# A change to a kernel

A Trainium2 kernel in raw Bass. Each change is traced through the code before it is run; then its result is given, and at the end why.

## The inputs

From the reference program:

~~~python
kernel_name = 'mk_cond_resid_d1_seqx_r2_6b83ad'
~~~

The reference program's inputs, by name, type and shape:

~~~text
x: float32 [16, 512, 512]
itok_BxS_0_999: int32 [16, 512]
itok_BxS_0_4: int32 [16, 512]
cond_512: float32 [16, 256]
cond_64: float32 [16, 64]
fside_Bx32_0: float32 [16, 32]
mask_BxS_ik0: int32 [16, 512]
L0_cond_pw_g: float32 [500, 512]
L0_cond_pw_b: float32 [500, 512]
L0_cond_cp_g: float32 [5, 512]
L0_cond_cp_b: float32 [5, 512]
L0_cond_tm_g: float32 [5, 512]
L0_cond_tm_b: float32 [5, 512]
L0_cond_ms_g: float32 [3, 512]
L0_cond_ms_b: float32 [3, 512]
L0_cond_mem_W1: float32 [256, 512]
L0_cond_mem_b1: float32 [512]
L0_cond_mem_W2: float32 [512, 512]
L0_cond_mem_b2: float32 [512]
L0_cond_mem_g: float32 [512]
L0_cond_mem_be: float32 [512]
L0_cond_noi_W1: float32 [64, 512]
L0_cond_noi_b1: float32 [512]
L0_cond_noi_W2: float32 [512, 512]
L0_cond_noi_b2: float32 [512]
L0_cond_noi_g: float32 [512]
L0_cond_noi_be: float32 [512]
L0_cond_res_W1: float32 [32, 512]
L0_cond_res_b1: float32 [512]
L0_cond_res_W2: float32 [512, 512]
L0_cond_res_b2: float32 [512]
L0_cond_res_g: float32 [512]
L0_cond_res_be: float32 [512]
L0_cond_int_W1: float32 [3072, 512]
L0_cond_int_b1: float32 [512]
L0_cond_int_W2: float32 [512, 512]
L0_cond_int_b2: float32 [512]
L0_cond_int_g: float32 [512]
L0_cond_int_be: float32 [512]
L0_cond_aw: float32 [6]
~~~

## The kernel

This version passes the check below. Parts that the changes do not touch are left out, as marked.

~~~python
from contextlib import ExitStack
import numpy as np
import concourse.bass as bass
from concourse import mybir
from concourse.alu_op_type import AluOpType as ALU
BATCHES, TOKENS, D = 16, 512, 512
P = 128
TT = TOKENS // P
FT = D // P
KT = 4 * FT
PAIRS = KT // 2
SLOTS = 4
STAGE = 6
EPS = 1e-5
NETS = 3
NR = NETS * 32
ORDER = [("x", f) for f in range(FT)]
for _f in range(FT):
    ORDER += [("t", _f), ("s", _f)]
# ... lines 20 to 25 stand in the diff
    ACT = mybir.ActivationFunctionType
# ... lines 27 to 30 left out
    with ExitStack() as ctx:
        def sb(name, shape, dt=f32):
            return ctx.enter_context(nc.sbuf_tensor(name, shape, dt))
        def sem(name):
            return ctx.enter_context(nc.semaphore(name))
# ... lines 36 to 38 left out
        xc = sb("xc", [P, FT, TOKENS])
        stats_bc = sb("stats_bc", [P, P, 2, TT])
        r_sb = sb("r_sb", [P, TT, D])
        cat_hi = sb("cat_hi", [P, SLOTS, 2, TOKENS], f32r)
        with ExitStack() as before:
            v_ring = before.enter_context(nc.sbuf_tensor("v_ring", [P, SLOTS, 2, TOKENS], f32))
        cat_lo = sb("cat_lo", [P, SLOTS, 2, TOKENS], f32r)
        with ExitStack() as prologue:
            def scratch(name, shape, dt=f32):
                return prologue.enter_context(nc.sbuf_tensor(name, shape, dt))
# ... lines 49 to 57 left out
        w1_hi = sb("w1_hi", [P, KT, D], f32r)
        with ExitStack() as before:
            w1_raw = before.enter_context(nc.sbuf_tensor("w1_raw", [P, KT, D], f32))
        w1_lo = sb("w1_lo", [P, KT, D], f32r)
        with ExitStack() as before:
            keep = before.enter_context(nc.sbuf_tensor("keep", [P, NETS * FT, D], f32))
# ... lines 64 to 67 left out
        class_tab = sb("class_tab", [P, 2, D], f32r)
        with ExitStack() as before:
            net_b2 = before.enter_context(nc.sbuf_tensor("net_b2", [NR, D], f32))
        class_bias = sb("class_bias", [P, D], f32r)
        onehot = sb("onehot", [P, TOKENS], f32r)
        scaled = sb("scaled", [P, TOKENS], f32r)
        ids_sb = sb("ids_sb", [P, TOKENS], i32)
# ... lines 75 to 77 left out
        row_ids = sb("row_ids", [P, BATCHES * 2 * TT], i32)
# ... lines 79 to 84 left out
        xmv = sb("xmv", [P, TT, 2])
        xve = sb("xve", [P, TT])
        xrs = sb("xrs", [P, TT])
        x_pack = sb("x_pack", [P, 2, 2, TT])
        split = sb("split", [P, 2, TT])
# ... lines 90 to 98 left out
        net_g = sb("net_g", [NR, D])
        nst = sb("nst", [P, 6])
        nmv = sb("nmv", [P, 2])
        nrs = sb("nrs", [P, 2])
        def part(name, *dims):
            at, n = small_at[name]
            v = small_sb[:, at:at + n]
# ... lines 106 to 112 stand in the diff
        hid_ps = ctx.enter_context(nc.psum_tensor("hid_ps", [P, FT, D], f32))
        made_ps = ctx.enter_context(nc.psum_tensor("made_ps", [P, 2, TOKENS], f32))
        o_ps = ctx.enter_context(nc.psum_tensor("o_ps", [P, 2, D], f32))
        last_ps = [made_ps[:, 0, :], made_ps[:, 1, :], o_ps[:, 0, :], o_ps[:, 1, :]]
        mean_on, dev_on = v_ring[:, 3, 1, :], [cat_lo[:, 2, i, :] for i in range(2)]
        sel_all, sel_dev = v_ring[:, 3, 0, 2 * P:3 * P], [cat_lo[:, 3, 0, i * P:(i + 1) * P] for i in range(2)]
        dev_ps, mean_ps = o_ps[:, 0, :], o_ps[:, 1, :]
        small_in = sem("small_in")
        rows_bc_in = sem("rows_bc_in")
        row_ids_in = sem("row_ids_in")
        net_rows_in = sem("net_rows_in")
# ... lines 124 to 129 stand in the diff
        dve_used = sem("dve_used")
# ... lines 131 to 136 left out
        dve_chain = sem("dve_chain")
        sum_begun = sem("sum_begun")
        sum_done = sem("sum_done")
        sum_hi_done = sem("sum_hi_done")
        sum_lo_done = sem("sum_lo_done")
        tab_hi_done = sem("tab_hi_done")
# ... lines 143 to 149 stand in the diff
        net_rs = sem("net_rs")
        m_rows = sem("m_rows")
        net_turned = sem("net_turned")
        mT_ready = sem("mT_ready")
        batch_summed = sem("batch_summed")
        batch_rows = sem("batch_rows")
        batch_turned = sem("batch_turned")
# ... lines 157 to 162 stand in the diff
        stored = [sem(f"stored{t}") for t in range(TT)]
# ... lines 164 to 169 left out
        xrs_done = sem("xrs_done")
# ... lines 171 to 179 stand in the diff
        yrs_done = sem("yrs_done")
# ... lines 181 to 183 left out
        xaggr = sem("xaggr")
        x_lo_done = sem("x_lo_done")
        centred = sem("centred")
        onehot_ready = sem("onehot_ready")
        scaled_ready = sem("scaled_ready")
# ... lines 189 to 202 left out
        x_hi_done = sem("x_hi_done")
# ... lines 204 to 209 left out
        used = sem("used")
# ... lines 211 to 222 left out
        tiles = []
        def add(tensor, row, rows=P):
# ... lines 225 to 227 left out
        NET = [add(W1s[0], c * P) for c in range(2)] + [add(W1s[n], 0, W1s[n].shape[0]) for n in (1, 2)]
        NETW2 = [add(W2s[n], k * P) for k in range(FT) for n in range(NETS)]
        W2 = [add(int_W2, k * P) for k in range(FT)]
        PE_TILES = NET + NETW2
# ... lines 232 to 234 left out
        def count(order, n):
            return order.index(n) + 1
# ... lines 237 to 245 left out
        def slot(n):
            return n % SLOTS
        block = ctx.enter_context(nc.Block())
        @block.sync
        def _(sp):
            def load_x(b):
                wait(sp, ymul, TT * b)
                sp.dma_start(x_sb[:, :, :], x_v[b]).then_inc(x_in, 16)
            def load_ids(b):
                wait(sp, onehot_ready, b)
                wait(sp, scaled_ready, b)
                sp.dma_start(ids_sb[:, :], ids[b]).then_inc(ids_in, 16)
# ... lines 258 to 265 stand in the diff
                wait(sp, centred, FT * b)
                wait(sp, scaled_ready, b)
                for v in range(2):
                    sp.dma_start(stats_bc[64 * v:64 * v + 64, :, :, :].rearrange("q p s t -> q (p s t)"),
# ... lines 270 to 274 left out
            def stage_load(n):
                src, rows_in_tile = tiles[n]
                if n >= STAGE:
                    released(sp, n - STAGE)
                sp.dma_start(stage[n % STAGE][0:rows_in_tile, :], src).then_inc(stage_in[n % STAGE], 16)
            def mod_load(i):
                kind, f = ORDER[i]
# ... lines 282 to 304 stand in the diff
            stage_load(NETW2[1])
            for i, v in enumerate((net_b2[:, :], net_g[:, :], net_be)):
                sp.dma_start(v, net_vecs[:, i, :]).then_inc(net_rows_in, 16)
# ... lines 308 to 344 left out
        def _(pool):
            def rstd(stat_sem, stat_count, ve, ve_sem, rs, rs_sem, mv, cols, nth):
                pool.wait_ge(stat_sem, stat_count)
                pool.tensor_tensor(ve[:, cols], mv[:, cols, 1], eps_col[:, cols], ALU.add).then_inc(ve_sem, 1)
                pool.wait_ge(ve_sem, nth)
# ... lines 350 to 371 stand in the diff
                    wait(pool, rows_in[t], 16 * b)
                pool.nop(nofuse=True)
                pool.tensor_copy(path_now[:, :], row_ids[:, bass.ds(b * 2 * TT, TT)]).then_inc(path_ready, 1)
# ... lines 375 to 399 left out
            def add_x(b, t):
# ... lines 401 to 415 stand in the diff
            pool.memset(eps_col[:, :], EPS).then_inc(half_ready, 1)
            pool.memset(split_by[:, :], 4097.0).then_inc(half_ready, 1)
            pool.memset(net_hidT[:, :, :], 0.0).then_inc(cols_cleared, 1)
            pool.memset(mT[:, :, :], 0.0).then_inc(cols_cleared, 1)
# ... lines 420 to 439 stand in the diff
            for t in range(TT):
# ... lines 441 to 443 left out
            for t in range(TT):
# ... lines 445 to 452 stand in the diff
                    gather(b + 1, 1)
# ... lines 454 to 494 left out
            pool.tensor_tensor(scaled[32:33, :], b2_bc[32:33, :], scaled[32:33, :].bitcast(f32),
                               ALU.subtract).then_inc(b2_ready, 1)
            pool.wait_ge(b2_ready, 1)
            for t in range(TT):
                out_rstd(BATCHES - 1, t)
# ... lines 500 to 506 stand in the diff
                act.activation(w1_hi[:, k, :], w1_raw[:, k, :], ACT.Copy).then_inc(sum_hi_done, 1)
            def w_high(i):
                j = SOURCE[ORDER[i][0]]
                act.wait_ge(mod_in[i - FT], 16)
                act.activation(w1_hi[:, i, :], w1_raw[:, i, :], ACT.Copy, scale=w_mix[:, j:j + 1]).then_inc(act_used, 1)
            def w2_high(k):
                if k == 0:
# ... lines 514 to 527 stand in the diff
                act.wait_ge(v_done, FT * b + j + 1)
                act.activation(cat_hi[:, slot(TS0 + j), :, :], v_ring[:, slot(TS0 + j), :, :], ACT.Copy).then_inc(ts_hi_done, 1)
            def h_high(b, i):
                act.wait_ge(filled, 6 * b + FT + i + 1)
                act.wait_ge(used, 6 * b + 3 + i)
                act.activation(cat_hi[:, slot(H0 + i), :, :], made_ps[:, :, :], ACT.Copy).then_inc(h_hi_done, 1)
# ... lines 534 to 537 left out
            def hidden(b, h):
                act.wait_ge(hid_done, FT * b + h + 1)
                wait(act, second_done, TT * b)
                act.activation(z_sb[:, h, :], hid_ps[:, h, :], ACT.Silu,
                               bias=batch_bias[:, h, bass.ds(b, 1)]).then_inc(z_done, 1)
# ... lines 543 to 587 stand in the diff
                for h in range(FT):
# ... lines 589 to 620 left out
        def _(dve):
            def link(ins):
                links[0] += 1
                ins.then_inc(dve_chain, 1)
                dve.wait_ge(dve_chain, links[0])
            def x_stats(b, t):
                if t == 0:
                    dve.wait_ge(x_in, 16 * (b + 1))
                dve.bn_stats(xst[:, t, :], x_sb[:, t, :]).then_inc(xstat, 1)
                dve.wait_ge(xstat, TT * b + t + 1)
                dve.nop(nofuse=True)
                dve.bn_aggr(xmv[:, t, :], xst[:, t, :]).then_inc(xaggr, 1)
# ... lines 633 to 639 left out
            def centre(b):
                dve.wait_ge(x_lo_done, 2 * (b + 1))
                stats_here(b)
                mean = stats_bc[:, :, 0, :].rearrange("q p t -> q t p").unsqueeze(1).to_broadcast([P, FT, TT, P])
                v = xc[:, :, :].rearrange("q f (t p) -> q f t p", t=TT)
                dve.tensor_tensor(v, v, mean, ALU.subtract).then_inc(centred, FT)
            def centre_tile(f):
# ... lines 647 to 652 stand in the diff
                    dve.wait_ge(biased, FT - 1)
                    dve.wait_ge(hid_done, 1)
# ... lines 655 to 665 stand in the diff
                                         ids_sb[:, :].rearrange("q (t p) -> q t p", t=TT), cls_val[:, 0:1],
                                         stats_bc[:, :, 1, :].rearrange("q p t -> q t p"),
                                         ALU.is_equal, ALU.mult).then_inc(scaled_ready, 1)
            def ts_mult(b, j):
                dve.wait_ge(filled, 6 * b + j + 1)
                if j == 0 or (isinstance(b, int) and b == 0):
                    dve.wait_ge(centred, FT * b + (j + 1 if isinstance(b, int) and b == 0 else FT))
                if j < 2:
                    wait(dve, hid_done, FT * b)
                else:
                    dve.wait_ge(used, 6 * b + j - 1)
                dve.tensor_tensor(v_ring[:, slot(TS0 + j), :, :], made_ps[:, :, :],
                                  xc[:, j:j + 1, :].to_broadcast([P, 2, TOKENS]), ALU.mult).then_inc(v_done, 1)
            def ts_low(b, j):
                dve.wait_ge(ts_hi_done, FT * b + j + 1)
                dve.tensor_tensor(cat_lo[:, slot(TS0 + j), :, :], v_ring[:, slot(TS0 + j), :, :],
                                  cat_hi[:, slot(TS0 + j), :, :].bitcast(f32), ALU.subtract).then_inc(ts_lo_done, 1)
            def h_low(b, i):
                dve.wait_ge(h_hi_done, 2 * b + i + 1)
                dve.tensor_tensor(cat_lo[:, slot(H0 + i), :, :], made_ps[:, :, :],
                                  cat_hi[:, slot(H0 + i), :, :].bitcast(f32), ALU.subtract).then_inc(h_lo_done, 1)
# ... lines 687 to 692 left out
            def y_add(b, t):
                n = TT * b + t + 1
                dve.wait_ge(ymul, n)
                dve.scalar_tensor_tensor(y_sb[:, t, :], y_sb[:, t, :], xrs[:, t:t + 1], pw_rows[:, t, D:2 * D],
                                         ALU.mult, ALU.add).then_inc(yadd, 1)
                dve.wait_ge(yadd, n)
                dve.bn_stats(yst[:, t, :], y_sb[:, t, :]).then_inc(ystat, 1)
                dve.wait_ge(ystat, n)
                dve.nop(nofuse=True)
                dve.bn_aggr(ymv[:, t, :], yst[:, t, :]).then_inc(yaggr, 1)
            def y_norm(b, t):
                n = TT * b + t + 1
                dve.wait_ge(yaggr, n)
                dve.wait_ge(class_rows_in[t], 16 * (b + 1))
                dve.scalar_tensor_tensor(y_sb[:, t, :], y_sb[:, t, :], ymv[:, t, 0:1], pw_rows[:, t, 0:D],
                                         ALU.subtract, ALU.mult).then_inc(yscaled, 1)
# ... lines 709 to 751 left out
            def out_sum(b, t):
# ... lines 753 to 756 left out
                dve.scalar_tensor_tensor(r_sb[:, t, :], o_sb[:, t % 2, :], frs[:, t:t + 1], be_bc,
                                         ALU.mult, ALU.add).then_inc(out_ready, 1)
# ... lines 759 to 783 stand in the diff
                    dve.wait_ge(sum_done, 2 * k + j)
            def w_low(i):
                n, j = MOD[i - FT], SOURCE[ORDER[i][0]]
                dve.wait_ge(act_used, count(ACT_TILES, n))
                dve.scalar_tensor_tensor(w1_lo[:, i, :], w1_raw[:, i, :], w_mix[:, j:j + 1],
                                         w1_hi[:, i, :].bitcast(f32), ALU.mult, ALU.subtract).then_inc(dve_used, 1)
            def w2_low(k):
                n = W2[k]
                dve.wait_ge(act_used, count(ACT_TILES, n))
                dve.tensor_tensor(w2_lo[:, k, :], stage[n % STAGE], w2_hi[:, k, :].bitcast(f32),
                                  ALU.subtract).then_inc(dve_used, 1)
            def class_columns():
# ... lines 796 to 800 left out
                for cols, at, shift in groups:
                    for base in (HI, AGAIN):
                        dve.tensor_copy(cols[:, :, base + at:base + at + 5], shift).then_inc(cols_ready, 1)
                dve.wait_ge(cols_ready, 6)
                for cols, at, shift in groups:
                    dve.tensor_tensor(cols[:, :, LO + at:LO + at + 5], shift,
# ... lines 807 to 814 stand in the diff
            def nets_stats():
                dve.wait_ge(pe_used, count(PE_TILES, NETW2[-1]))
                dve.wait_ge(net_rows_in, 16 * 3)
                link(dve.tensor_tensor(net_h[:, :], o_ps[0:NR, 0, :], net_b2[:, :], ALU.add))
                link(dve.bn_stats(nst[0:NR, :], net_h[:, :]))
# ... lines 820 to 829 stand in the diff
                for n in range(NETS):
# ... lines 831 to 839 stand in the diff
                    dve.tensor_scalar(batch_bias[:, h, :], o_ps[:, 0, h * BATCHES:(h + 1) * BATCHES],
                                      ib1_cols[:, h:h + 1], None, ALU.add).then_inc(batch_bias_ready, 1)
            links = [0]
            dve.wait_ge(small_in, 16)
# ... lines 844 to 846 left out
            link(dve.reduce_sum(w_tmp[:, 2:3], w_mix, AX.X))
            link(dve.reciprocal(w_tmp[:, 3:4], w_tmp[:, 2:3]))
            dve.tensor_scalar(w_mix, w_mix, w_tmp[:, 3:4], None, ALU.mult).then_inc(mix_ready, 1)
# ... lines 850 to 877 stand in the diff
                y_mul(0, 0)
                y_mul(0, 1)
                ts_mult(0, 2)
                y_mul(0, 2)
                y_mul(0, 3)
                ts_low(0, 2)
# ... lines 884 to 926 stand in the diff
                y_add(b, 2)
                ts_low(b, 1)
                y_add(b, 3)
                y_norm(b, 2)
# ... lines 931 to 977 left out
# ... lines 978 to 995 stand in the diff
                pe.wait_ge(dve_used, count(DVE_TILES, MOD[i]))
                pe.matmul(o_ps[:, 1, :], class_cols[:, i, :], w1_hi[:, FT + i, :], start=(i == 0), stop=False)
                ins = pe.matmul(o_ps[:, 1, :], class_cols[:, i, :], w1_lo[:, FT + i, :], start=False, stop=(i == MODS - 1))
# ... lines 999 to 1029 left out
            def fill(b, j):
                if j == 0:
                    wait(pe, h_lo_done, 2 * b)
                    pe.wait_ge(scaled_ready, b + 1)
                    if isinstance(b, int) and b == 0:
                        pe.wait_ge(tables_ready, 1)
                else:
                    pe.wait_ge(v_done, FT * b + j)
                for i in range(2):
                    ins = pe.matmul(made_ps[:, i, :], class_tab[:, i, j * P:(j + 1) * P], scaled[:, :],
                                    start=True, stop=True)
                ins.then_inc(filled, 1)
# ... lines 1042 to 1052 left out
            def first_part(k, h, start=False, stop=False):
                hi, lo = cat_hi[:, slot(k // 2), k % 2, :], cat_lo[:, slot(k // 2), k % 2, :]
                cols = slice(h * P, (h + 1) * P)
                acc = hid_ps[:, h, :]
                pe.matmul(acc, w1_hi[:, k, cols], hi, start=start, stop=False)
                pe.matmul(acc, w1_hi[:, k, cols], lo, start=False, stop=False)
                return pe.matmul(acc, w1_lo[:, k, cols], hi, start=False, stop=stop)
# ... lines 1060 to 1066 left out
            def pair(b, n):
                pair_ready(b, n)
                for k in (2 * n, 2 * n + 1):
                    if isinstance(b, int) and b == 0:
                        pe.wait_ge(dve_used, count(DVE_TILES, MOD[k - FT]))
                    for h in range(FT):
                        ins = first_part(k, h)
                ins.then_inc(used, 1)
            def first_pair(b):
                pair_ready(b, 0)
                pe.wait_ge(onehot_ready, b + 1)
                for h in range(FT):
                    pe.wait_ge(z_done, FT * (b - 1) + h + 1)
                    bias(h, start=True)
# ... lines 1081 to 1103 stand in the diff
                for h in range(FT):
                    ins = first_part(2 * n + half, h)
                if half:
                    ins.then_inc(used, 1)
# ... lines 1108 to 1123 left out
            def second(b, t):
# ... lines 1125 to 1131 left out
                for k in range(FT):
                    pe.matmul(acc, hid_hi[:, k, cols], w2_hi[:, k, :], start=(k == 0), stop=False)
                    pe.matmul(acc, hid_lo[:, k, cols], w2_hi[:, k, :], start=False, stop=False)
                    ins = pe.matmul(acc, hid_hi[:, k, cols], w2_lo[:, k, :], start=False, stop=(k == FT - 1))
                ins.then_inc(second_done, 1)
            def last_second(t):
# ... lines 1138 to 1143 left out
                for k in range(FT):
# ... lines 1145 to 1148 left out
# ... lines 1149 to 1160 stand in the diff
                    nets_output(i)
                fill(0, 3)
# ... lines 1163 to 1180 left out
            def chunk(b, last=False):
# ... lines 1182 to 1203 left out
                    last_pairs(b, h)
# ... lines 1205 to 1211 stand in the diff
                chunk(i + 2)
            chunk(BATCHES - 1, last=True)
_NETS = ["mem", "noi", "res"]
def kernel(**inputs):
# ... lines 1216 to 1229 left out
    def cols(v):
        return v.reshape(FT, P).T
    def turned(tab):
        t = tab.T.reshape(FT, P, -1).transpose(1, 0, 2)
# ... lines 1234 to 1241 stand in the diff
            n = len(cond(name))
            class_of[at:at + n, 0] = np.arange(n)
    fold = np.zeros((P, BATCHES), np.float32)
    net_vecs = np.zeros((NETS, 32, 3, D), np.float32)
# ... lines 1246 to 1248 left out
    pieces = dict(
# ... lines 1250 to 1254 left out
        sT=np.concatenate([features_first(given(n)) for n in ("cond_512", "cond_64", "fside_Bx32_0")], axis=1),
        shifts=np.concatenate([turned(cond(n)) for n in ("tm_b", "ms_b", "cp_b")], axis=1),
        fold=fold,
    )
    small_at, at = {}, 0
# ... lines 1260 to 1267 left out
        xT=put("xT", xs.reshape(BATCHES, P, TT, FT, P).transpose(0, 4, 3, 2, 1).reshape(BATCHES, P, FT * TOKENS)),
        ids=put("ids", np.where((np.arange(P) % 32 < SCL)[:, None], by_column(cls), by_column(scl))),
        pid=put("pid", np.stack([pathway.reshape(BATCHES, P, TT), cls.reshape(BATCHES, P, TT)], axis=2)
                .transpose(1, 0, 2, 3).reshape(P, BATCHES * 2 * TT)),
        cp=put("cp", cond("cp_g")),
        small=put("small", np.concatenate(list(pieces.values()), axis=1)), small_at=small_at,
        tm_g=put("tm_g", cond("tm_g")), ms_g=put("ms_g", cond("ms_g")),
# ... lines 1275 to 1279 left out
        int_W1=put("int_W1", cond("int_W1")), int_W2=put("int_W2", cond("int_W2")),
# ... lines 1281 to 1285 left out
~~~

## The check

Each version is built for the chip and then run in the instruction-level simulator with its race detector on. The run must end, and the outputs must be finite and agree with the reference within bounds. A version can fail by a data race, a semaphore race, a deadlock, NaN or inf, wrong values, a read of memory that it has not written, or a refusal by the build. The simulator fills memory that was never written with NaN and refuses most reads of bytes that still belong to an earlier tile.

## Change 1, to the kernel above

~~~diff
--- before.py
+++ after.py
@@ -20,6 +20,7 @@
 ORDER += [("h", f) for f in range(FT)]
 MODS = KT - FT
 TS0, H0 = 2, 6
+WARM = (18, 4)
 HI, LO, AGAIN, SCL = 0, 32, 64, 16
 def build(nc, x, xT, ids, pid, small, small_at, tm_g, ms_g, rows, net_vecs, pw, cp, W1s, W2s, int_W1, int_W2, out):
     f32, f32r, i32 = mybir.dt.float32, mybir.dt.float32r, mybir.dt.int32
@@ -106,7 +107,7 @@
             return v.rearrange("p (a b) -> p a b", b=dims[0]) if dims else v
         w_mix, ident, cls_val = part("aw"), part("identity"), part("class_of")
         b1_cols, ib1_cols = part("b1T"), part("ib1T")
-        sT, shifts, fold = part("sT", BATCHES), part("shifts", 5), part("fold")
+        sT, shifts, fold = part("sT", 32), part("shifts", 5), part("fold")
         stage = [r_sb[:, 0, :], r_sb[:, 1, :], stage_more[:, 0, :], stage_more[:, 1, :], r_sb[:, 2, :], r_sb[:, 3, :]]
         tab_raw = y_sb[:, 2:4, :]
         net_be = rows_bc[0:NR, 2, :]
@@ -124,6 +125,7 @@
         table_in = sem("table_in")
         tab_cleared = sem("tab_cleared")
         sum_in = [sem(f"sum_in{k}") for k in range(FT)]
+        sum_more_in = [sem(f"sum_more_in{k}") for k in range(FT)]
         stage_in = [sem(f"stage_in{i}") for i in range(STAGE)]
         mod_in = [sem(f"mod_in{k}") for k in range(FT, KT)]
         pe_used = sem("pe_used")
@@ -143,7 +145,10 @@
         tables_ready = sem("tables_ready")
         cols_ready = sem("cols_ready")
         class_summed = sem("class_summed")
+        class_bias_hi = sem("class_bias_hi")
         class_bias_ready = sem("class_bias_ready")
+        net_hid_rows = sem("net_hid_rows")
+        net_hid_turned = sem("net_hid_turned")
         net_silu = sem("net_silu")
         net_stats = sem("net_stats")
         net_ve = sem("net_ve")
@@ -157,6 +162,7 @@
         batch_bias_ready = sem("batch_bias_ready")
         x_in = sem("x_in")
         xT_in = sem("xT_in")
+        xT_half_in = sem("xT_half_in")
         ids_in = sem("ids_in")
         stats_out = sem("stats_out")
         stats_in = [sem(f"stats_in{i}") for i in range(2)]
@@ -171,9 +177,9 @@
         xsplit = sem("xsplit")
         x_packed = sem("x_packed")
         sel_ready = sem("sel_ready")
-        first_split = sem("first_split")
         mean_diag = sem("mean_diag")
         dev_diag = sem("dev_diag")
+        rest_diag = sem("rest_diag")
         mean_spread = sem("mean_spread")
         dev_spread = sem("dev_spread")
         yve_done = sem("yve_done")
@@ -258,8 +264,16 @@
             def load_xT(b):
                 wait(sp, v_done, FT * b)
                 sp.dma_start(xc[:, :, :].rearrange("q f j -> q (f j)"), xT[b]).then_inc(xT_in, 16)
+            def load_xT_half(i):
+                sp.dma_start(xc[:, 2 * i:2 * i + 2, :].rearrange("q f j -> q (f j)"),
+                             xT[0][:, 2 * i * TOKENS:(2 * i + 2) * TOKENS]).then_inc((xT_half_in, xT_in)[i], 16)
+            def keep_load(k):
+                for j in range(NETS):
+                    row = (2 + j) * D + k * P
+                    sp.dma_start(keep[:, NETS * k + j, :], int_W1[row:row + P, :]
+                                 ).then_inc((sum_in if j == 0 else sum_more_in)[k], 16)
             def spread_stats(b):
-                sp.wait_ge(x_packed, 4 * b)
+                sp.wait_ge(x_packed, 4 * b + 2)
                 sp.dma_start(stats_dram.rearrange("v p m -> p v m"),
                              x_pack[:, :, :, :].rearrange("p v s t -> p v (s t)")).then_inc(stats_out, 16)
                 sp.wait_ge(stats_out, 16 * b)
@@ -282,23 +296,21 @@
                 row = SOURCE[kind] * D + f * P
                 sp.dma_start(w1_raw[:, i, :], int_W1[row:row + P, :]).then_inc(mod_in[i - FT], 16)
             sp.dma_start(small_sb[:, :], small).then_inc(small_in, 16)
+            load_xT_half(0)
+            keep_load(0)
             load_x(0)
-            load_xT(0)
-            sp.wait_ge(tab_cleared, 1)
-            for base in (HI, LO, AGAIN):
-                sp.dma_start(tab_raw[base:base + 5, 0, :], tm_g).then_inc(table_in, 16)
-                sp.dma_start(tab_raw[base + SCL:base + SCL + 3, 1, :], ms_g).then_inc(table_in, 16)
-            for k in range(FT):
-                for j in range(NETS):
-                    row = (2 + j) * D + k * P
-                    sp.dma_start(keep[:, NETS * k + j, :], int_W1[row:row + P, :]).then_inc(sum_in[k], 16)
-                if k == 1:
-                    load_ids(0)
-                    sp.dma_start(row_ids[:, :], pid).then_inc(row_ids_in, 16)
-            for i in range(FT, FT + 6):
-                mod_load(i)
+            keep_load(1)
+            load_xT_half(1)
+            load_ids(0)
+            keep_load(2)
+            keep_load(3)
+            mod_load(FT)
+            mod_load(FT + 1)
             for n in NET:
                 stage_load(n)
+            for i in range(FT + 2, FT + 6):
+                mod_load(i)
+            sp.dma_start(row_ids[:, :], pid).then_inc(row_ids_in, 16)
             for i in range(FT + 6, KT):
                 mod_load(i)
             stage_load(NETW2[0])
@@ -350,22 +362,22 @@
                 pool.tensor_tensor(rs[:, cols], ve[:, cols], minus_half[:, cols], ALU.pow).then_inc(rs_sem, 1)
             def x_rstd(b):
                 if isinstance(b, int) and b == 1:
-                    pool.wait_ge(dev_diag, 2)
+                    pool.wait_ge(dev_diag, 1)
+                    pool.wait_ge(rest_diag, 1)
                 else:
                     wait(pool, stats_out, 16 * (b - 1))
                 rstd(xaggr, TT * (b + 1), xve, xve_done, xrs, xrs_done, xmv, slice(0, TT), b + 1)
-                if isinstance(b, int) and b == 0:
-                    return
                 pool.nop(nofuse=True)
-                pool.tensor_copy(x_pack[:, 0, 0, :], xmv[:, :, 0]).then_inc(x_packed, 1)
-                pool.tensor_copy(x_pack[:, 1, 0, :], xmv[:, :, 0]).then_inc(x_packed, 1)
+                if not (isinstance(b, int) and b == 0):
+                    pool.tensor_copy(x_pack[:, 0, 0, :], xmv[:, :, 0]).then_inc(x_packed, 1)
+                    pool.tensor_copy(x_pack[:, 1, 0, :], xmv[:, :, 0]).then_inc(x_packed, 1)
                 pool.wait_ge(xrs_done, b + 1)
                 pool.tensor_tensor(split[:, 0, :], xrs[:, :], split_by[:, :], ALU.mult).then_inc(xsplit, 1)
-                pool.wait_ge(xsplit, 2 * b - 1)
+                pool.wait_ge(xsplit, 2 * b + 1)
                 pool.tensor_tensor(split[:, 1, :], split[:, 0, :], xrs[:, :], ALU.subtract).then_inc(xsplit, 1)
-                pool.wait_ge(xsplit, 2 * b)
+                pool.wait_ge(xsplit, 2 * b + 2)
                 pool.tensor_tensor(x_pack[:, 0, 1, :], split[:, 0, :], split[:, 1, :], ALU.subtract).then_inc(x_packed, 1)
-                pool.wait_ge(x_packed, 4 * b - 1)
+                pool.wait_ge(x_packed, 4 * b + 1)
                 pool.tensor_tensor(x_pack[:, 1, 1, :], xrs[:, :], x_pack[:, 0, 1, :], ALU.subtract).then_inc(x_packed, 1)
             def path_ids(b):
                 for t in range(TT):
@@ -401,15 +413,12 @@
                 pool.wait_ge(out_ready, TT * b + t + 1)
                 pool.nop(nofuse=True)
                 pool.dma_start(r_sb[:, t, :], x_v[b][:, t, :], accum_op=ALU.add).then_inc(added[t], 16)
-            def sum_low(k):
-                pool.wait_ge(sum_hi_done, k + 1)
-                pool.tensor_tensor(w1_lo[:, k, :], w1_raw[:, k, :], w1_hi[:, k, :].bitcast(f32),
-                                   ALU.subtract).then_inc(sum_lo_done, 1)
             def net_rstd():
                 pool.wait_ge(net_stats, 1)
                 pool.tensor_tensor(nrs[0:NR, 0:1], nmv[0:NR, 1:2], eps_col[0:NR, 0:1], ALU.add).then_inc(net_ve, 1)
                 pool.wait_ge(net_ve, 1)
                 pool.tensor_tensor(nrs[0:NR, 1:2], nrs[0:NR, 0:1], minus_half[0:NR, 0:1], ALU.pow).then_inc(net_rs, 1)
+            pool.memset(sel_all, 1.0).then_inc(sel_ready, 1)
             pool.memset(tab_raw, 0.0).then_inc(tab_cleared, 1)
             pool.memset(class_cols[:, :, :].bitcast(f32), 0.0).then_inc(cols_cleared, 1)
             pool.memset(minus_half[:, :], -0.5).then_inc(half_ready, 1)
@@ -420,20 +429,10 @@
             pool.memset(cat_lo[:, 3, 0, 0:P // 2].bitcast(f32), 1.0).then_inc(sel_ready, 1)
             pool.memset(cat_lo[:, 3, 0, P // 2:P + P // 2].bitcast(f32), 0.0).then_inc(sel_ready, 1)
             pool.memset(cat_lo[:, 3, 0, P + P // 2:2 * P].bitcast(f32), 1.0).then_inc(sel_ready, 1)
-            pool.memset(sel_all, 1.0).then_inc(sel_ready, 1)
             pool.wait_ge(cols_cleared, 3)
             pool.wait_ge(half_ready, 3)
             pool.wait_ge(sel_ready, 4)
             x_rstd(0)
-            pool.wait_ge(xrs_done, 1)
-            sum_low(0)
-            pool.wait_ge(sum_lo_done, 1)
-            pool.wait_ge(tab_hi_done, 1)
-            pool.tensor_tensor(class_tab[LO:LO + 32, :, :], tab_raw[LO:LO + 32, :, :],
-                               class_tab[LO:LO + 32, :, :].bitcast(f32), ALU.subtract).then_inc(tables_ready, 1)
-            pool.wait_ge(tables_ready, 1)
-            for k in range(1, FT):
-                sum_low(k)
             pool.wait_ge(row_ids_in, 16)
             path_ids(0)
             class_ids(0)
@@ -445,8 +444,8 @@
                 y_rstd(0, t)
             def chunk(b, first=False, last=False):
                 if first:
+                    net_rstd()
                     x_rstd(b + 1)
-                    net_rstd()
                 if not last:
                     path_ids(b + 1)
                     gather(b + 1, 0)
@@ -500,7 +499,7 @@
         @block.scalar
         def _(act):
             def sum_first(k):
-                act.wait_ge(sum_in[k], 16 * NETS)
+                act.wait_ge(sum_in[k], 16)
                 act.activation(w1_raw[:, k, :], keep[:, NETS * k, :], ACT.Copy, scale=w_mix[:, 2:3]).then_inc(sum_begun, 1)
             def sum_high(k):
                 act.wait_ge(sum_done, 2 * (k + 1))
@@ -514,14 +513,35 @@
                     act.wait_ge(batch_rows, 1)
                 stage_wait(act, W2[k])
                 act.activation(w2_hi[:, k, :], stage[W2[k] % STAGE], ACT.Copy).then_inc(act_used, 1)
+            def nets_rows():
+                act.wait_ge(pe_used, count(PE_TILES, NET[-1]))
+                act.activation(net_h[:, :], o_ps[0:NR, 0, :], ACT.Copy).then_inc(net_hid_rows, 1)
             def nets_silu():
-                act.wait_ge(pe_used, count(PE_TILES, NET[-1]))
+                act.wait_ge(net_hid_turned, 1)
                 act.wait_ge(cols_cleared, 2)
                 for i in range(NETS * FT):
-                    act.activation(net_hidT[:, i, 0:BATCHES], o_ps[:, 0, i * BATCHES:(i + 1) * BATCHES],
+                    at = i % FT * NR + i // FT * 32
+                    act.activation(net_hidT[:, i, 0:BATCHES], o_ps[:, 0, at:at + BATCHES],
                                    ACT.Silu, bias=b1_cols[:, i:i + 1]).then_inc(net_silu, 1)
+            def mean_diagonal():
+                act.wait_ge(xaggr, TT)
+                for t in range(TT):
+                    act.activation(mean_on[:, t * P:(t + 1) * P], ident, ACT.Copy,
+                                   scale=xmv[:, t, 0:1]).then_inc(mean_diag, 1)
+            def rest_diagonal():
+                act.wait_ge(x_packed, 2)
+                for t in range(TT):
+                    ins = act.activation(dev_on[1][:, t * P:(t + 1) * P], ident, ACT.Copy, scale=x_pack[:, 1, 1, t:t + 1])
+                ins.then_inc(rest_diag, 1)
+            def class_high():
+                act.wait_ge(class_summed, 1)
+                act.wait_ge(net_stats, 1)
+                act.activation(class_bias[:, :], o_ps[:, 1, :], ACT.Copy).then_inc(class_bias_hi, 1)
+            def batch_copy():
+                act.wait_ge(batch_summed, 1)
+                act.activation(net_h[:, :], o_ps[0:NR, 1, :], ACT.Copy).then_inc(batch_rows, 1)
             def x_high(b, i):
-                act.wait_ge(xT_in, 16 * (b + 1))
+                act.wait_ge(xT_half_in if isinstance(b, int) and b == 0 and i == 0 else xT_in, 16 * (b + 1))
                 wait(act, used, 6 * (b - 1) + 5 + i)
                 act.activation(cat_hi[:, slot(i), :, :], xc[:, 2 * i:2 * i + 2, :], ACT.Copy).then_inc(x_hi_done, 1)
             def ts_high(b, j):
@@ -543,45 +563,54 @@
             def hidden_high(b, i):
                 act.wait_ge(z_done, FT * b + 2 * i + 2)
                 act.activation(hid_hi[:, 2 * i:2 * i + 2, :], z_sb[:, 2 * i:2 * i + 2, :], ACT.Copy).then_inc(hid_hi_done, 1)
+            act.wait_ge(tab_cleared, 1)
+            for base in (HI, LO, AGAIN):
+                act.dma_start(tab_raw[base:base + 5, 0, :], tm_g).then_inc(table_in, 16)
+                act.dma_start(tab_raw[base + SCL:base + SCL + 3, 1, :], ms_g).then_inc(table_in, 16)
             act.wait_ge(mix_max, 1)
             act.activation(w_mix, w_mix, ACT.Exp, bias=w_tmp[:, 0:1]).then_inc(mix_exp, 1)
+            x_high(0, 0)
             act.wait_ge(mix_ready, 1)
-            x_high(0, 0)
             sum_first(0)
-            x_high(0, 1)
             act.wait_ge(table_in, 16 * 6)
             act.activation(class_tab[:, :, :], tab_raw, ACT.Copy).then_inc(tab_hi_done, 1)
             sum_high(0)
             sum_first(1)
+            x_high(0, 1)
+            sum_high(1)
             sum_first(2)
-            sum_high(1)
+            mean_diagonal()
+            sum_high(2)
             sum_first(3)
-            sum_high(2)
+            rest_diagonal()
             sum_high(3)
             def first_chunk():
                 w_high(4)
                 w_high(5)
+                ts_high(0, 0)
+                nets_rows()
                 w_high(6)
                 w_high(7)
-                ts_high(0, 0)
+                ts_high(0, 1)
+                nets_silu()
                 w_high(8)
                 w_high(9)
-                nets_silu()
-                ts_high(0, 1)
                 w_high(10)
                 w_high(11)
+                ts_high(0, 2)
                 w_high(12)
                 w_high(13)
-                ts_high(0, 2)
                 w_high(14)
                 w_high(15)
                 ts_high(0, 3)
                 for t in range(TT):
                     y_hat(0, t)
+                h_high(0, 0)
+                class_high()
+                h_high(0, 1)
                 x_high(1, 0)
-                h_high(0, 0)
                 x_high(1, 1)
-                h_high(0, 1)
+                batch_copy()
                 for k in range(FT):
                     w2_high(k)
                 act.wait_ge(batch_bias_ready, FT)
@@ -647,6 +676,14 @@
                 dve.wait_ge(x_lo_done, f // 2 + 1)
                 dve.wait_ge(mean_spread, 1)
                 dve.tensor_tensor(xc[:, f, :], xc[:, f, :], mean_ps, ALU.subtract).then_inc(centred, 1)
+            def onehot_first():
+                dve.wait_ge(ids_in, 16)
+                dve.tensor_scalar(onehot[:, :], ids_sb[:, :], cls_val[:, 0:1], None, ALU.is_equal).then_inc(onehot_ready, 1)
+            def scaled_first():
+                dve.wait_ge(ids_in, 16)
+                dve.wait_ge(dev_spread, 1)
+                dve.scalar_tensor_tensor(scaled[:, :], ids_sb[:, :], cls_val[:, 0:1], dev_ps,
+                                         ALU.is_equal, ALU.mult).then_inc(scaled_ready, 1)
             def onehots(b):
                 dve.wait_ge(ids_in, 16 * (b + 1))
                 if isinstance(b, int) and b == 1:
@@ -655,11 +692,6 @@
                 else:
                     wait(dve, used, 6 * (b - 1) + 1)
                 dve.tensor_scalar(onehot[:, :], ids_sb[:, :], cls_val[:, 0:1], None, ALU.is_equal).then_inc(onehot_ready, 1)
-                if isinstance(b, int) and b == 0:
-                    dve.wait_ge(dev_spread, 1)
-                    dve.scalar_tensor_tensor(scaled[:, :], ids_sb[:, :], cls_val[:, 0:1], dev_ps,
-                                             ALU.is_equal, ALU.mult).then_inc(scaled_ready, 1)
-                    return
                 stats_here(b)
                 wait(dve, filled, 6 * (b - 1) + FT)
                 dve.scalar_tensor_tensor(scaled[:, :].rearrange("q (t p) -> q t p", t=TT),
@@ -759,25 +791,21 @@
             def diagonal(out, stat):
                 return dve.tensor_tensor(out.rearrange("q (t p) -> q t p", t=TT), ident.unsqueeze(1).to_broadcast([P, TT, P]),
                                          stat.unsqueeze(2).to_broadcast([P, TT, P]), ALU.mult)
-            def x_means():
-                dve.wait_ge(xaggr, TT)
+            def dev_diagonal():
+                dve.wait_ge(x_packed, 1)
                 dve.nop(nofuse=True)
-                diagonal(mean_on, xmv[:, :, 0]).then_inc(mean_diag, 1)
-            def x_deviations():
-                dve.wait_ge(xrs_done, 1)
-                dve.tensor_scalar(split[:, 0, :], xrs[:, :], 4097.0, None, ALU.mult).then_inc(first_split, 1)
-                dve.wait_ge(first_split, 1)
-                dve.tensor_tensor(split[:, 1, :], split[:, 0, :], xrs[:, :], ALU.subtract).then_inc(first_split, 1)
-                dve.wait_ge(first_split, 2)
-                dve.tensor_tensor(x_pack[:, 0, 1, :], split[:, 0, :], split[:, 1, :], ALU.subtract).then_inc(first_split, 1)
-                dve.wait_ge(first_split, 3)
-                dve.tensor_tensor(x_pack[:, 1, 1, :], xrs[:, :], x_pack[:, 0, 1, :], ALU.subtract).then_inc(first_split, 1)
-                dve.wait_ge(first_split, 4)
-                dve.nop(nofuse=True)
-                for i in range(2):
-                    diagonal(dev_on[i], x_pack[:, i, 1, :]).then_inc(dev_diag, 1)
+                diagonal(dev_on[0], x_pack[:, 0, 1, :]).then_inc(dev_diag, 1)
+            def tab_low():
+                dve.wait_ge(tab_hi_done, 1)
+                dve.tensor_tensor(class_tab[LO:LO + 32, :, :], tab_raw[LO:LO + 32, :, :],
+                                  class_tab[LO:LO + 32, :, :].bitcast(f32), ALU.subtract).then_inc(tables_ready, 1)
+            def sum_low(k):
+                dve.wait_ge(sum_hi_done, k + 1)
+                dve.tensor_tensor(w1_lo[:, k, :], w1_raw[:, k, :], w1_hi[:, k, :].bitcast(f32),
+                                  ALU.subtract).then_inc(sum_lo_done, 1)
             def sum_blocks(k):
                 dve.wait_ge(sum_begun, k + 1)
+                dve.wait_ge(sum_more_in[k], 16 * (NETS - 1))
                 for j in (1, 2):
                     dve.scalar_tensor_tensor(w1_raw[:, k, :], keep[:, NETS * k + j, :], w_mix[:, 2 + j:3 + j], w1_raw[:, k, :],
                                              ALU.mult, ALU.add).then_inc(sum_done, 1)
@@ -807,8 +835,7 @@
                                       cols[:, :, HI + at:HI + at + 5].bitcast(f32),
                                       ALU.subtract).then_inc(cols_ready, 1)
             def class_rows():
-                dve.wait_ge(class_summed, 1)
-                link(dve.tensor_copy(class_bias[:, :], o_ps[:, 1, :]))
+                dve.wait_ge(class_bias_hi, 1)
                 dve.tensor_tensor(class_bias[AGAIN:AGAIN + 32, :], o_ps[AGAIN:AGAIN + 32, 1, :],
                                   class_bias[AGAIN:AGAIN + 32, :].bitcast(f32),
                                   ALU.subtract).then_inc(class_bias_ready, 1)
@@ -820,10 +847,10 @@
                 dve.bn_aggr(nmv[0:NR, :], nst[0:NR, :]).then_inc(net_stats, 1)
             def nets_norm():
                 dve.wait_ge(net_rs, 1)
-                link(dve.tensor_scalar(net_h[:, :], net_h[:, :], nmv[0:NR, 0:1], nrs[0:NR, 1:2],
-                                       ALU.subtract, ALU.mult))
-                link(dve.tensor_tensor(net_h[:, :], net_h[:, :], net_g[:, :], ALU.mult))
-                dve.tensor_tensor(net_h[:, :], net_h[:, :], net_be, ALU.add).then_inc(m_rows, 1)
+                link(dve.scalar_tensor_tensor(net_h[:, :], net_h[:, :], nmv[0:NR, 0:1], net_g[:, :],
+                                              ALU.subtract, ALU.mult))
+                dve.scalar_tensor_tensor(net_h[:, :], net_h[:, :], nrs[0:NR, 1:2], net_be,
+                                         ALU.mult, ALU.add).then_inc(m_rows, 1)
             def nets_weigh():
                 dve.wait_ge(net_turned, 1)
                 turned = o_ps[:, 0, 0:FT * NR].rearrange("p (k q) -> p k q", q=NR)
@@ -831,9 +858,6 @@
                     cols = slice(32 * n, 32 * n + BATCHES)
                     dve.tensor_scalar(mT[:, :, cols], turned[:, :, cols], w_mix[:, 2 + n:3 + n], None,
                                       ALU.mult).then_inc(mT_ready, 1)
-            def batch_copy():
-                dve.wait_ge(batch_summed, 1)
-                dve.tensor_copy(net_h[:, :], o_ps[0:NR, 1, :]).then_inc(batch_rows, 1)
             def add_b1():
                 dve.wait_ge(batch_turned, 1)
                 for h in range(FT):
@@ -850,28 +874,36 @@
             dve.wait_ge(mix_ready, 1)
             def first_chunk():
                 class_columns()
-                for t in range(TT):
-                    x_stats(0, t)
                 x_low(0, 0)
-                x_means()
                 sum_blocks(0)
-                x_deviations()
+                x_stats(0, 0)
+                sum_low(0)
+                x_stats(0, 1)
+                x_stats(0, 2)
+                x_stats(0, 3)
+                sum_blocks(1)
+                tab_low()
+                sum_low(1)
                 x_low(0, 1)
-                for k in range(1, FT):
-                    sum_blocks(k)
-                onehots(0)
+                sum_blocks(2)
+                dev_diagonal()
+                sum_low(2)
+                sum_blocks(3)
+                scaled_first()
+                sum_low(3)
                 centre_tile(0)
                 w_low(4)
                 w_low(5)
                 ts_mult(0, 0)
+                onehot_first()
                 centre_tile(1)
+                ts_low(0, 0)
+                ts_mult(0, 1)
                 w_low(6)
-                ts_low(0, 0)
                 w_low(7)
-                ts_mult(0, 1)
                 centre_tile(2)
+                ts_low(0, 1)
                 centre_tile(3)
-                ts_low(0, 1)
                 w_low(8)
                 w_low(9)
                 dve.wait_ge(tables_ready, 1)
@@ -884,43 +916,45 @@
                 w_low(10)
                 w_low(11)
                 y_add(0, 0)
+                y_add(0, 1)
                 ts_mult(0, 3)
-                y_add(0, 1)
-                ts_low(0, 3)
                 y_add(0, 2)
                 y_add(0, 3)
+                ts_low(0, 3)
+                w_low(12)
+                for t in range(TT):
+                    y_norm(0, t)
+                w_low(13)
+                w_low(14)
+                w_low(15)
+                nets_stats()
+                h_low(0, 0)
+                class_rows()
+                nets_norm()
+                h_low(0, 1)
                 for t in range(TT):
                     x_stats(1, t)
-                for t in range(TT):
-                    y_norm(0, t)
-                for i in range(12, KT):
-                    w_low(i)
-                nets_stats()
                 x_low(1, 0)
-                h_low(0, 0)
-                nets_norm()
-                h_low(0, 1)
-                class_rows()
+                nets_weigh()
                 x_low(1, 1)
-                nets_weigh()
-                centre(1)
                 y_mul(1, 0)
                 y_mul(1, 1)
-                batch_copy()
+                centre(1)
                 add_b1()
                 onehots(1)
-                for k in range(FT):
-                    w2_low(k)
-                y_add(1, 0)
-                y_add(1, 1)
-                y_norm(1, 0)
-                y_norm(1, 1)
-                dve.wait_ge(rows_bc_in, 16)
             def chunk(b, last=False):
                 ts_mult(b, 0)
                 hidden_low(b - 1, 0)
                 ts_low(b, 0)
                 hidden_low(b - 1, 1)
+                if isinstance(b, int) and b == 1:
+                    for k in range(FT):
+                        w2_low(k)
+                    y_add(b, 0)
+                    y_add(b, 1)
+                    y_norm(b, 0)
+                    y_norm(b, 1)
+                    dve.wait_ge(rows_bc_in, 16)
                 y_mul(b, 2)
                 y_mul(b, 3)
                 ts_mult(b, 1)
@@ -978,18 +1012,17 @@
             last_sum(TT - 1)
         @block.tensor
         def _(pe):
-            def nets_hidden(n):
-                parts = (0, 1) if n == 0 else (n + 1,)
-                for c in parts:
+            def nets_hidden():
+                for c in range(NETS + 1):
+                    n, depth = max(c - 1, 0), tiles[NET[c]][1]
                     stage_wait(pe, NET[c])
-                for h in range(FT):
-                    i = n * FT + h
-                    for c in parts:
-                        depth = tiles[NET[c]][1]
-                        ins = pe.matmul(o_ps[:, 0, i * BATCHES:(i + 1) * BATCHES],
-                                        stage[NET[c] % STAGE][0:depth, h * P:(h + 1) * P], sT[0:depth, c, :],
-                                        start=(c == parts[0]), stop=(c == parts[-1]))
-                ins.then_inc(pe_used, len(parts))
+                    pe.matmul(o_ps[32 * n:32 * n + 32, 0, :], sT[0:depth, c, :], stage[NET[c] % STAGE][0:depth, :],
+                              start=(c != 1), stop=(c != 0)).then_inc(pe_used, 1)
+            def nets_hidden_turn():
+                pe.wait_ge(net_hid_rows, 1)
+                for k in range(FT):
+                    ins = pe.transpose(o_ps[:, 0, k * NR:(k + 1) * NR], net_h[:, k * P:(k + 1) * P], ident[0:NR, 0:NR])
+                ins.then_inc(net_hid_turned, 1)
             def class_sum(i):
                 if i == 0:
                     pe.wait_ge(cols_ready, 9)
@@ -1081,23 +1114,34 @@
                     first_part(0, h)
                     ins = first_part(1, h)
                 ins.then_inc(used, 1)
-            def spread_first():
+            def warm(n):
+                for i in range(n):
+                    pe.matmul(mean_ps[:, 0:P], sel_all, sel_all, start=True, stop=True)
+            def mean_first():
+                pe.wait_ge(mean_diag, TT)
+                pe.matmul(mean_ps, sel_all, mean_on, start=True, stop=True).then_inc(mean_spread, 1)
+            def dev_first():
                 pe.wait_ge(sel_ready, 4)
-                pe.wait_ge(mean_diag, 1)
-                pe.matmul(mean_ps, sel_all, mean_on, start=True, stop=True).then_inc(mean_spread, 1)
-                pe.wait_ge(dev_diag, 2)
+                pe.wait_ge(dev_diag, 1)
                 pe.matmul(dev_ps, sel_dev[0], dev_on[0], start=True, stop=False)
+                pe.wait_ge(rest_diag, 1)
                 pe.matmul(dev_ps, sel_dev[1], dev_on[1], start=False, stop=True).then_inc(dev_spread, 1)
-            def x_pairs():
-                for k in range(FT):
-                    pe.wait_ge(sum_lo_done, k + 1)
-                    pe.wait_ge(x_lo_done, k // 2 + 1)
-                    for h in range(FT):
-                        ins = first_part(k, h, start=(k == 0))
-                    if k % 2:
-                        ins.then_inc(used, 1)
-                    if k == 2:
-                        fill(0, 0)
+            def x_high_part(k):
+                hi, lo = cat_hi[:, slot(k // 2), k % 2, :], cat_lo[:, slot(k // 2), k % 2, :]
+                pe.wait_ge(sum_hi_done, k + 1)
+                pe.wait_ge(x_hi_done, k // 2 + 1)
+                for h in range(FT):
+                    pe.matmul(hid_ps[:, h, :], w1_hi[:, k, h * P:(h + 1) * P], hi, start=(k == 0), stop=False)
+                pe.wait_ge(x_lo_done, k // 2 + 1)
+                for h in range(FT):
+                    pe.matmul(hid_ps[:, h, :], w1_hi[:, k, h * P:(h + 1) * P], lo, start=False, stop=False)
+            def x_low_part(k):
+                hi = cat_hi[:, slot(k // 2), k % 2, :]
+                pe.wait_ge(sum_lo_done, k + 1)
+                for h in range(FT):
+                    ins = pe.matmul(hid_ps[:, h, :], w1_lo[:, k, h * P:(h + 1) * P], hi, start=False, stop=False)
+                if k % 2:
+                    ins.then_inc(used, 1)
             def half_pair(b, n, half):
                 if half == 0:
                     pair_ready(b, n)
@@ -1149,12 +1193,24 @@
                     ins = pe.matmul(last_ps[t], hid_hi[:, k, cols], w2_lo[:, k, :], start=False, stop=(k == FT - 1))
                 ins.then_inc(second_done, 1)
             def first_chunk():
-                spread_first()
-                x_pairs()
-                for n in range(NETS):
-                    nets_hidden(n)
+                pe.wait_ge(sel_ready, 1)
+                warm(WARM[0])
+                x_high_part(0)
+                x_low_part(0)
+                warm(WARM[1])
+                x_high_part(1)
+                x_low_part(1)
+                mean_first()
+                x_high_part(2)
+                x_low_part(2)
+                dev_first()
+                x_high_part(3)
+                fill(0, 0)
+                x_low_part(3)
+                nets_hidden()
                 fill(0, 1)
                 pair(0, 2)
+                nets_hidden_turn()
                 fill(0, 2)
                 pair(0, 3)
                 for i in range(6):
@@ -1205,7 +1261,6 @@
                 if last:
                     for t in range(TT):
                         last_second(t)
-            pe.wait_ge(small_in, 16)
             first_chunk()
             chunk(1)
             with pe.Fori(0, BATCHES - 3) as i:
@@ -1234,8 +1289,8 @@
         return np.pad(t, ((0, 0), (0, 0), (0, 5 - t.shape[2]))).reshape(P, -1)
     def features_first(v):
         t = v.T
-        t = np.pad(t, ((0, -len(t) % P), (0, 0)))
-        return t.reshape(-1, P, BATCHES).transpose(1, 0, 2).reshape(P, -1)
+        t = np.pad(t, ((0, -len(t) % P), (0, 32 - BATCHES)))
+        return t.reshape(-1, P, 32).transpose(1, 0, 2).reshape(P, -1)
     class_of = np.full((P, 1), -1.0, np.float32)
     for base in (HI, LO, AGAIN):
         for name, at in (("tm_g", base), ("ms_g", base + SCL)):
~~~

### Trace

1. The hunks, in order.
 - WARM (18, 4); sT becomes 32 wide. New semaphores: sum_more_in[4], class_bias_hi, net_hid_rows, net_hid_turned, xT_half_in, rest_diag. first_split goes.
 - SP: xT[0] is split in halves, keep_load splits sum_in, the queue is reordered, and the table DMAs move to ACT.
 - Pool: x_rstd(0) now does the split, sum_low and the table subtraction leave, sel_all is cleared first, net_rstd precedes x_rstd.
 - ACT: gains nets_rows, mean_diagonal, rest_diagonal, class_high, batch_copy.
 - DVE: gains tab_low, sum_low, scaled_first, onehot_first, dev_diagonal. class_rows, x_stats(1) and w2_low move.
 - PE: nets_hidden is transposed in layout, x_pairs splits in two, warm matmuls appear, and the small_in wait goes.
 - Host: features_first pads to 32 columns.

2. SP counts. sum_in[k] gets 16 from j=0, and sum_first waits 16. sum_more_in[k] gets 32, and sum_blocks waits `16 * (NETS - 1)` = 32. Both waits are totals, so no partial DMA completion can meet them. x_high(0,0) waits xT_half_in 16 for xc[0:2]; x_high(0,1) waits xT_in 16 for xc[2:4]. For b=1, xT_in must reach 32, which is half(1) plus load_xT(1). The counts agree.

3. Pool counts. x_packed gets 2 at b=0, then 4 per batch. At b=1 the third write makes 5, matching `4 * b + 1`, and the total is 6, matching SP's `4 * b + 2`. xsplit: b=0 waits 1 and 2; b=1 waits 3 and 4, matching `2 * b + 1` and `2 * b + 2`.

4. Does x_rstd(1) overwrite x_pack under its readers? dev_diagonal (DVE) reads half 0 and rest_diagonal (ACT) half 1. Pool waits dev_diag 1 and rest_diag 1, so both reads are finished.

5. xmv is now read by ACT in mean_diagonal and rewritten by DVE in x_stats(1,t), which has no ACT wait of its own. The chain is mean_diag 4, then PE's mean_first, then mean_spread, which `dve.wait_ge(mean_spread, 1)` in centre_tile awaits before x_stats(1). Ordered. Pool's reads of xmv precede x_packed, which dev_diagonal awaits; that also covers xrs for y_add(0,t).

6. The removed PE wait on small_in: who now orders ident and sT? warm reads only sel_all after sel_ready 1, which is the first of Pool's sel memsets. x_high_part(0) waits sum_hi_done 1, which follows ACT's wait on mix_ready, which DVE raises after small_in 16. sT is read later still.

7. Scratch inside the ring. v_ring is released before cat_lo is allocated, so the two appear to share bytes: sel_all and mean_on lie in slot 3, dev_on in slot 2. ts_mult(0,0) writes slot 2 after filled 1, and fill(0,0) follows dev_first on PE. ts_mult(0,1) writes slot 3 after filled 2, behind every warm matmul. TensorE matmuls complete in program order, as the Trainium skill's page on TensorE says, so those increments cover the earlier reads. x_low writes slots 0 and 1 only.

8. The start of the run, engine against engine.
 - DVE: x_low(0,0) needs x_high(0,0), which precedes ACT's mix_ready wait. sum_low(0) needs sum_high(0), after sum_done 2 and table_in 96. tab_cleared is Pool's second memset, so ACT's six DMAs start.
 - sum_low(1) needs sum_done 4, after sum_blocks(1). sum_low(2) sits behind mean_diagonal, which needs xaggr 4; all four x_stats precede it. dev_diagonal needs Pool's x_packed 1, also only after xaggr 4.
 - scaled_first needs dev_spread: PE has sum_lo_done 3 by then, and rest_diagonal comes after sum_first(3) with x_packed 2. sum_low(3) needs sum_done 8 from sum_blocks(3), already issued. PE's x_high_part(3) and fill(0,0) then proceed. There is no cycle here.

9. Bank 0 of o_ps. scaled_first reads dev_ps; nets_hidden overwrites it after fill(0,0), which waits scaled_ready 1. nets_hidden: c=0 start, c=1 stop into partitions 0–31; c=2 into 32–63; c=3 into 64–95. start clears only the quadrant written, by the Trainium skill's page on PSUM, so the groups are separate. pe_used rises by 4 in all, one per tile; nets_rows waits for the fourth and reads only [0:NR]. Padded columns are zeros, so all 96 rows are written. The four transposes take 4×96 = 384 columns, after net_hid_rows. Silu index: i=5 gives n=1, k=1, at = 96+32 = 128, the correct block.

10. First-chunk middle. ACT's nets_rows follows ts_high(0,0), which needs v_done 1; DVE reaches ts_mult(0,0) after w_low(4), w_low(5), already raised by ACT. ts_high(0,1) needs v_done 2, which needs fill(0,1), behind nets_hidden only. The turn needs net_hid_rows, earlier on ACT. pair(0,3) needs w_low(7) and ts_low(0,1); ACT supplies both before w_high(8).

11. Bank 1. The centre_tile reads precede class_sum if that follows fill(0,3): v_done 3 follows centre_tile(3) on DVE. class_bias seems to share bytes with net_b2; class_high waits net_stats, after the net_b2 read. class_rows waits class_bias_hi. It precedes nets_weigh on DVE, so the batch sum through mT_ready comes after both reads of bank 1.

12. net_h. It is written by nets_rows, read by the turn, rewritten by nets_stats after nets_output (fed by net_silu), then by nets_norm, then by ACT's batch_copy after batch_summed. The nets_norm algebra is unchanged: ((h−mean)·g)·rstd + be.

13. Can the later reorder hang? class_rows now stands before nets_norm and h_low(0,1), so class_summed must not need m_rows or h_lo_done 2 on PE. That PE order is left out. x_high(1,1) needs used 6, which is pair 5 (ts, not h), so it does not need h_low. net_rstd before x_rstd(1) fits x_stats(1) after nets_norm. SP's position of spread_stats(1) is left out. In chunk(1), w2_low follows ts_low(1,0) and hidden_low(0,1); ACT's w2_high comes before hidden(0,·), so its inputs exist.

14. Operands. ACT Copy with a per-partition scale already serves w_high. DMAs from ACT are HWDGE. sT grows 256 bytes per partition. The SBUF total cannot be formed.

15. No printed line gives a fault. The riskiest new access is mean_diagonal's read of xmv across engines, closed by `dve.wait_ge(mean_spread, 1)`. The residual risk is a hang around class_rows in unseen PE order. The version is expected to pass.

Verdict before the run: it passes the check (chance of passing: 75 in 100).

### Result

The version passed the check.

## Why change 1 passed

A near version failed with a data race:

~~~text
RaceCondition: Single-core race (core 0)
WRITE(class_bias) without proper synchronization with prior op READ(net_b2) which is DVE instruction #85, but this WRITE is only synchronized with DVE instructions through #84.
Prior Instruction I-1339 : DVE TensorTensor wait:S[net_rows_in]>=48 out=[dt.float32@net_h_set:[[512, 96], [1, 512]]] in=[dt.float32@o_ps_set:[[1024, 96], [1, 512]], dt.float32@net_b2_set:[[512, 96], [1, 512]]] op=AluOpType.add  update:S[dve_chain]++1
[cut]
~~~

From that version to this one:

~~~diff
--- before.py
+++ after.py
@@ -445,6 +445,6 @@
             def chunk(b, first=False, last=False):
                 if first:
+                    net_rstd()
                     x_rstd(b + 1)
-                    net_rstd()
                 if not last:
                     path_ids(b + 1)
@@ -536,4 +536,5 @@
             def class_high():
                 act.wait_ge(class_summed, 1)
+                act.wait_ge(net_stats, 1)
                 act.activation(class_bias[:, :], o_ps[:, 1, :], ACT.Copy).then_inc(class_bias_hi, 1)
             def batch_copy():
~~~

The place most easily broken is class_high. It moves the first write of class_bias from DVE, where class_rows ran behind nets_stats, to ACT. net_b2 was allocated in a released stack just before class_bias, so the two share bytes; the message's pair confirms it.

The near version lacked `act.wait_ge(net_stats, 1)`. Its message reports a write of class_bias unordered with the net_b2 read by I-1339, DVE instruction #85, the writer being synchronized only through #84. I-1339 is the add in nets_stats; no id is printed for the writer, but it is class_high's activation: class_rows, the only other printed writer of class_bias, stands on DVE behind the add and `link`'s wait for it. `class_summed` orders ACT with PE's sums, not with that add.

net_stats is raised by the closing bn_aggr, and `link` makes DVE wait for the add first, so class_high's write follows the read. In the kernel before the change the DVE chain inside nets_stats, with class_rows on the same engine, gave this order.

The other hunk removes a cycle (not run as a hang): with x_rstd(1) first, Pool would wait for xaggr 8, while DVE's nets_norm, placed before x_stats(1), waits for net_rs. The rule, that accesses to shared bytes by two engines, at least one of them a write, need proper synchronization, comes from the message and the code.

The trace in hindsight. The forecast was right. Step 11 decided it: "class_high waits net_stats, after the net_b2 read". Step 13 touched the net_rstd order without naming the cycle it avoids.

False: step 1, "sel_all is cleared first"; it is set to 1.0. Step 10, "behind nets_hidden only"; fill(0,1) also waits `v_done` 1. Step 15, "The riskiest new access is mean_diagonal's read"; the near run failed at the class_bias write.

Steps 11, 12 and 13 rested on left-out PE order and on nets_output; step 13 also on SP's spread_stats position. The pass settles that no hang arises around class_rows in the simulator, and that the SBUF total fits. It settles nothing on a chip.

To carry over. When a write moves to another engine, check who last read the bytes under an earlier tensor's name; the old engine's order no longer protects them, and a wait on a semaphore raised after that read must.
